# A change to a kernel

A Trainium2 kernel in Tile. Each change is traced through the code before it is run; then its result is given, and at the end why.

## The inputs

The reference program's inputs, by name, type and shape:

~~~text
L0_attn_x: float32 [1, 2048, 256]
L0_attn_w_qkv: float32 [768, 256]
L0_attn_w_out: float32 [256, 256]
L0_ffn_rg_w: float32 [16, 256]
L0_ffn_ru_w: float32 [16, 256]
L0_ffn_extra_scale: float32 [16]
L0_ffn_extra_bias: float32 [16]
L0_ffn_Wg: float32 [16, 176, 256]
L0_ffn_Wu: float32 [16, 176, 256]
L0_ffn_Wd: float32 [16, 256, 176]
L0_ffn_Sg: float32 [352, 256]
L0_ffn_Su: float32 [352, 256]
L0_ffn_Sd: float32 [256, 352]
L0_c: float32 [1, 256]
L0_wmod: float32 [256, 1536]
~~~

## The kernel

This version passes the check below.

~~~python
from contextlib import ExitStack
import concourse.bass as bass
import concourse.tile as tile
from concourse import mybir
from concourse.masks import make_identity
from concourse._compat import with_exitstack
F32 = mybir.dt.float32
BF16 = mybir.dt.bfloat16
I32 = mybir.dt.int32
AF = mybir.ActivationFunctionType
ALU = mybir.AluOpType
AX = mybir.AxisListType
PSUM = bass.MemoryType.PSUM
DRAM = bass.MemoryType.DRAM
P = 128
E = 256
KC = E // P
HD = 16
W = 64
TB = 512
NT = TB // P
NEG = -1.0e30
LOW = -3.0e38
EPS = 1e-5
@with_exitstack
def adaln_block_kernel(
    ctx: ExitStack,
    tc: tile.TileContext,
    x: bass.AP,
    w_qkv_t: bass.AP,
    w_out_t: bass.AP,
    w_router_t: bass.AP,
    extra_scale: bass.AP,
    extra_bias: bass.AP,
    w_gu_t: bass.AP,
    w_down_t: bass.AP,
    s_gate_t: bass.AP,
    s_up_t: bass.AP,
    s_down_t: bass.AP,
    c: bass.AP,
    w_mod: bass.AP,
    out: bass.AP,
):
    nc = tc.nc
    S = x.shape[0]
    NB = S // TB
    NE = extra_scale.shape[1]
    TOPK = 4
    DI = w_gu_t.shape[2] // 2
    DH = DI // 2
    SH = s_gate_t.shape[1]
    SJ = -(-SH // P)
    RS = S + P
    NBLK = S * TOPK // P + NE - 1
    RW = E + NE + 4
    NA = 2
    BIG = 65536.0
    assert RS * (NE + 1) < BIG and NBLK <= P
    const = ctx.enter_context(tc.tile_pool(name="const", bufs=1))
    keep = ctx.enter_context(tc.tile_pool(name="keep", bufs=1))
    dram = ctx.enter_context(tc.tile_pool(name="dram", bufs=1, space=DRAM))
    xs = []
    for b in range(NB):
        xs.append(keep.tile([P, NT, E], F32, tag=f"x{b}", name=f"x{b}"))
    x_v = x.rearrange("(b t p) d -> b p t d", p=P, t=NT)
    out_v = out.rearrange("(b t p) d -> b p t d", p=P, t=NT)
    c_sb = const.tile([P, KC], F32, name="c_sb")
    wqkv = const.tile([P, KC, 3 * E], F32, name="wqkv")
    wo = const.tile([P, KC, E], F32, name="wo")
    wr = const.tile([P, KC, 2 * NE], F32, name="wr")
    scale_b = const.tile([P, NE], F32, name="scale_b")
    bias_b = const.tile([P, NE], F32, name="bias_b")
    wd = const.tile([DH, 2, NE, E], F32, name="wd")
    sg = const.tile([P, KC, SH], F32, name="sg")
    su = const.tile([P, KC, SH], F32, name="su")
    sd = const.tile([P, SJ, E], F32, name="sd")
    wgu = const.tile([P, KC, NE, 2 * DI], F32, name="wgu")
    flat = wgu[:, :, :, :].rearrange("p k e n -> p (k e n)")
    used = 0
    def ring(count, size):
        nonlocal used
        first, used = used, used + count * size
        assert used <= KC * NE * 2 * DI
        i = 0
        while True:
            at = first + i % count * size
            yield flat[:, at : at + size]
            i += 1
    q_ring = ring(2, KC * TB * 2)
    k_ring = ring(2, KC * (W + TB))
    v_ring = {"ve": ring(9, E), "vo": ring(8, E)}
    def rows(w):
        return w.rearrange("(k p) n -> p k n", p=P)
    ident = const.tile([P, P], F32, name="ident")
    make_identity(nc, ident)
    eps_b = const.tile([P, 1], F32, name="eps_b")
    nc.vector.memset(eps_b, EPS)
    parity = const.tile([P, 2], F32, name="parity")
    by_parity = ident[:, :].rearrange("p (a t d) -> p t a d", t=2, d=HD)
    for par in range(2):
        nc.vector.tensor_reduce(parity[:, par : par + 1], by_parity[:, par], AX.XY, ALU.add)
    nc.vector.tensor_scalar(parity, parity, HD**-0.5, None, ALU.mult)
    mask = const.tile([P, 4, 2 * W], BF16, name="mask")
    mask0 = const.tile([P, 4, 2 * W], BF16, name="mask0")
    nc.gpsimd.memset(mask[0:W], 0.0)
    nc.gpsimd.affine_select(
        out=mask[0:W], in_=mask[0:W], compare_op=ALU.is_ge, fill=NEG, base=0,
        pattern=[[0, 4], [1, 2 * W]], channel_multiplier=-1,
    )
    nc.gpsimd.affine_select(
        out=mask[0:W], in_=mask[0:W], compare_op=ALU.is_ge, fill=NEG, base=W,
        pattern=[[0, 4], [-1, 2 * W]], channel_multiplier=1,
    )
    nc.vector.tensor_copy(mask[W:P], mask[0:W])
    nc.vector.tensor_copy(mask0, mask)
    nc.vector.memset(mask0[:, 0, 0:W], NEG)
    ident_b = const.tile([P, P], BF16, name="ident_b")
    nc.vector.tensor_copy(ident_b, ident)
    of_head = const.tile([P, 2], F32, name="of_head")
    nc.vector.memset(of_head, 0.0)
    for h in range(2):
        nc.vector.memset(of_head[W * h : W * h + W, h : h + 1], 1.0)
    before = const.tile([P, P], BF16, name="before")
    nc.gpsimd.memset(before, 1.0)
    nc.gpsimd.affine_select(
        out=before, in_=before, compare_op=ALU.is_gt, fill=0.0, base=0,
        pattern=[[1, P]], channel_multiplier=-1,
    )
    ones_b = const.tile([P, P], BF16, name="ones_b")
    nc.vector.memset(ones_b, 1.0)
    token = const.tile([P, S // P], I32, name="token")
    nc.gpsimd.iota(token, pattern=[[TB, NB], [1, NT]], base=0, channel_multiplier=NT)
    first_i = const.tile([P, NE], I32, name="first_i")
    nc.gpsimd.iota(first_i, pattern=[[-RS, NE]], base=int(BIG), channel_multiplier=0)
    first = const.tile([P, NE], F32, name="first")
    nc.vector.tensor_copy(first, first_i)
    step_i = const.tile([P, S // P], I32, name="step_i")
    nc.gpsimd.iota(step_i, pattern=[[P, S // P]], base=0, channel_multiplier=0)
    step = const.tile([P, S // P], F32, name="step")
    nc.vector.tensor_copy(step, step_i)
    lane_i = const.tile([P, 1], I32, name="lane_i")
    nc.gpsimd.iota(lane_i, pattern=[[0, 1]], base=0, channel_multiplier=1)
    lane = const.tile([P, 1], F32, name="lane")
    nc.vector.tensor_copy(lane, lane_i)
    ones_e = const.tile([P, NE], F32, name="ones_e")
    nc.vector.memset(ones_e, 1.0)
    blank = const.tile([P, RW], F32, name="blank")
    nc.vector.memset(blank, 0.0)
    nc.gpsimd.iota(
        blank[:, E + NE :].bitcast(I32), pattern=[[0, RW - E - NE]], base=S, channel_multiplier=1
    )
    taken = const.tile([P, NE], BF16, name="taken")
    nc.vector.memset(taken, 0.0)
    mod = const.tile([P, 6, KC], F32, name="mod")
    hT = [keep.tile([P, KC, TB], F32, tag=f"hT{b}", name=f"hT{b}") for b in range(NB)]
    slots = dram.tile([RS * NE + P, RW], F32, name="slots")
    sums_of = [dram.tile([S + P, E], F32, name=f"sum{i}") for i in range(NA)]
    written = {"slots": []}
    def apart(ins, name):
        ins = getattr(ins, "ins", ins)
        tc.declare_no_dep(ins, group=name, reason="no two of these write one row")
        tc.add_to_no_dep_group(name, ins)
        written[name].append(ins)
    def behind(ins, name):
        ins = getattr(ins, "ins", ins)
        for w in written[name]:
            tc.add_manual_dep(
                ins, w.name,
                mybir.DependencyInfo(mybir.DependencyClass.Sync, mybir.DependencyReason.DATA),
                reason="it reads what these write",
            )
        written[name].clear()
    apart(nc.sync.dma_start(out=slots[RS * NE :, :], in_=blank), "slots")
    def sigmoid(pool, shape, src, tag):
        t = pool.tile(shape, F32, tag=tag, name=tag)
        nc.scalar.activation(t, src, AF.Exp, scale=-1.0)
        nc.vector.tensor_scalar(t, t, 1.0, None, ALU.add)
        nc.vector.reciprocal(t, t)
        return t
    def norm_t(pool, psum, xb, half, dst, xn=None):
        mv = pool.tile([P, NT, 2], F32, tag="mv", name="mv")
        rstd = pool.tile([P, NT], F32, tag="rstd", name="rstd")
        for t in range(NT):
            st = pool.tile([P, 6], F32, tag="st", name="st")
            nc.vector.bn_stats(st, xb[:, t, :])
            nc.vector.bn_aggr(mv[:, t, :], st)
        yield
        nc.scalar.activation(rstd, mv[:, :, 1], AF.Sqrt, bias=eps_b[:, 0:1])
        nc.vector.reciprocal(rstd, rstd)
        if xn is None:
            xn = pool.tile([P, NT, E], F32, tag="xn", name="xn", bufs=1)
        for t in range(NT):
            nc.vector.tensor_scalar(
                xn[:, t, :], xb[:, t, :], mv[:, t, 0:1], rstd[:, t : t + 1],
                ALU.subtract, ALU.mult,
            )
        for k in range(KC):
            yield
            ps = psum.tile([P, NT, P], F32, tag="mm", name="ps_xt")
            for t in range(NT):
                nc.tensor.transpose(ps[:, t, :], xn[:, t, k * P : (k + 1) * P], ident)
            nc.scalar.activation(
                dst[:, k, :], ps[:, :, :].rearrange("p t q -> p (t q)"), AF.Identity,
                bias=mod[:, 3 * half, k : k + 1], scale=mod[:, 3 * half + 1, k : k + 1],
            )
    wmod_v = rows(w_mod)
    wmod = [
        hT[1][:, :, :],
        hT[2][:, :, :].rearrange("p k n -> p (k n)").unsqueeze(1),
        hT[3][:, :, :].rearrange("p k n -> p (k n)").unsqueeze(1),
    ]
    nc.sync.dma_start(out=c_sb, in_=c)
    nc.sync.dma_start(out=xs[0], in_=x_v[0])
    nc.sync.dma_start(out=wmod[0], in_=wmod_v[:, :, 0 : 2 * E])
    nc.sync.dma_start(out=wqkv, in_=rows(w_qkv_t))
    for k in range(KC):
        nc.sync.dma_start(out=wmod[1 + k], in_=wmod_v[:, k : k + 1, 2 * E :])
    nc.sync.dma_start(out=wo, in_=rows(w_out_t))
    nc.sync.dma_start(out=sd[:, 0 : SH // P, :], in_=s_down_t[0 : SH // P * P].rearrange(
        "(j p) n -> p j n", p=P
    ))
    if SH % P:
        nc.sync.dma_start(out=sd[0 : SH % P, SH // P, :], in_=s_down_t[SH // P * P : SH])
    for b in range(1, NB):
        nc.sync.dma_start(out=xs[b], in_=x_v[b])
    nc.sync.dma_start(out=wr, in_=rows(w_router_t))
    nc.sync.dma_start(out=scale_b, in_=extra_scale.to_broadcast([P, NE]))
    nc.sync.dma_start(out=bias_b, in_=extra_bias.to_broadcast([P, NE]))
    nc.sync.dma_start(out=sg, in_=rows(s_gate_t))
    nc.sync.dma_start(out=su, in_=rows(s_up_t))
    nc.sync.dma_start(out=wd, in_=w_down_t)
    for acc in sums_of:
        nc.sync.dma_start(
            out=acc[:, :].rearrange("(n p) e -> p n e", p=P),
            in_=blank[:, 0:E].unsqueeze(1).to_broadcast([P, S // P + 1, E]),
        )
    sc = sigmoid(const, [P, KC], c_sb, "sc")
    nc.vector.tensor_tensor(sc, sc, c_sb, ALU.mult)
    gate = const.tile([P, 2, E], F32, name="gate")
    def wmod_at(v, k):
        if v < 2:
            return wmod[0][:, k, v * E : (v + 1) * E]
        return wmod[1 + k][:, 0, (v - 2) * E : (v - 1) * E]
    def shift_scale(psum, half):
        ps = psum.tile([P, 2, KC], F32, tag="mm", name="ps_mod")
        for i in range(2):
            for m in range(KC):
                for k in range(KC):
                    nc.tensor.matmul(
                        ps[:, i, m : m + 1],
                        lhsT=wmod_at(3 * half + i, k)[:, m * P : (m + 1) * P],
                        rhs=sc[:, k : k + 1],
                        start=(k == 0), stop=(k == KC - 1),
                    )
        nc.vector.tensor_copy(mod[:, 3 * half, :], ps[:, 0, :])
        nc.vector.tensor_scalar(mod[:, 3 * half + 1, :], ps[:, 1, :], 1.0, None, ALU.add)
    def gates(pool, psum):
        shift_scale(psum, 1)
        yield
        sc_rows = pool.tile([P, KC, P], F32, tag="part", name="sc_rows")
        nc.vector.tensor_copy(sc_rows, sc[:, :].unsqueeze(2).to_broadcast([P, KC, P]))
        ps = psum.tile([P, 2, E], F32, tag="mm", name="ps_gate")
        for half in range(2):
            for k in range(KC):
                nc.tensor.matmul(
                    ps[:, half, :], lhsT=sc_rows[:, k, :], rhs=wmod_at(3 * half + 2, k),
                    start=(k == 0), stop=(k == KC - 1),
                )
        nc.vector.tensor_copy(gate, ps)
        yield
        size = pool.tile([P, 2, E], F32, tag="sm", name="size", bufs=4)
        nc.vector.scalar_tensor_tensor(size, gate, -1.0, gate, ALU.mult, ALU.max)
        nc.vector.tensor_scalar(size, size, 0.25, None, ALU.max)
        nc.vector.tensor_scalar(gate, gate, 0.0, 2.0, ALU.is_ge, ALU.mult)
        nc.vector.scalar_tensor_tensor(gate, gate, -1.0, size, ALU.add, ALU.mult)
        yield
        g = gate[:, 0:1, :].to_broadcast([P, KC, E])
        nc.vector.tensor_tensor(wo, wo, g, ALU.mult)
        yield
        for j in range(SJ):
            w = sd[0 : min(P, SH - j * P), j, :]
            nc.gpsimd.tensor_tensor(w, w, gate[0 : w.shape[0], 1, :], ALU.mult)
    with ExitStack() as actx:
        wa = actx.enter_context(tc.tile_pool(name="wa", bufs=2))
        ps_mm = actx.enter_context(tc.tile_pool(name="ps_mm", bufs=2, space=PSUM))
        ps_s = actx.enter_context(tc.tile_pool(name="ps_s", bufs=5, space=PSUM))
        wr_ = actx.enter_context(tc.tile_pool(name="wr_", bufs=2))
        ps_av = actx.enter_context(tc.tile_pool(name="ps_av", bufs=1, space=PSUM))
        k_before = None
        ve_next = next(v_ring["ve"])
        nc.vector.memset(ve_next[0:W], 0.0)
        def front(b):
            nonlocal k_before, ve_next
            yield from norm_t(wa, ps_mm, xs[b], 0, hT[b])
            qz = next(q_ring).rearrange("p (k n h q) -> p k n h q", k=KC, h=2, q=W)
            kT = next(k_ring).rearrange("p (k n) -> p k n", k=KC)
            for m in range(KC):
                yield
                ps = ps_mm.tile([P, TB], F32, tag="mm", name="ps_q")
                for k in range(KC):
                    nc.tensor.matmul(
                        ps, lhsT=wqkv[:, k, m * P : (m + 1) * P], rhs=hT[b][:, k, :],
                        start=(k == 0), stop=(k == KC - 1),
                    )
                by_chunk = ps[:, :].rearrange("p (n q) -> p n q", q=W)
                nc.vector.tensor_scalar(qz[:, m, :, 0, :], by_chunk, parity[:, 0:1], None, ALU.mult)
                nc.scalar.mul(qz[:, m, :, 1, :], by_chunk, parity[:, 1:2])
            for m in range(KC):
                yield
                ps = ps_mm.tile([P, TB], F32, tag="mm", name="ps_k")
                for k in range(KC):
                    nc.tensor.matmul(
                        ps, lhsT=wqkv[:, k, E + m * P : E + (m + 1) * P], rhs=hT[b][:, k, :],
                        start=(k == 0), stop=(k == KC - 1),
                    )
                nc.scalar.copy(kT[:, m, W:], ps)
            if k_before is None:
                nc.vector.memset(kT[:, :, 0:W], 0.0)
            else:
                nc.vector.tensor_copy(kT[:, :, 0:W], k_before[:, :, TB:])
            k_before = kT
            window = []
            for t in range(NT):
                yield
                vo = next(v_ring["vo"])
                ve, ve_next = ve_next, next(v_ring["ve"])
                ps = ps_mm.tile([P, E], F32, tag="mm", name="ps_v")
                for k in range(KC):
                    nc.tensor.matmul(
                        ps, lhsT=hT[b][:, k, t * P : (t + 1) * P], rhs=wqkv[:, k, 2 * E :],
                        start=(k == 0), stop=(k == KC - 1),
                    )
                nc.scalar.copy(vo, ps)
                nc.vector.tensor_copy(ve[W:P], ps[0:W])
                nc.vector.tensor_copy(ve_next[0:W], ps[W:P])
                window += [ve, vo]
            heads[b] = qz, kT, window
        def shared(b, hidden, psum):
            hs = []
            for j in range(SJ):
                n = min(P, SH - j * P)
                h = hidden()
                hs.append(h)
                pg, pu = psum(), psum()
                for ps, w in ((pg, sg), (pu, su)):
                    for k in range(KC):
                        nc.tensor.matmul(
                            ps[0:n], lhsT=w[:, k, j * P : j * P + n], rhs=hT[b][:, k, :],
                            start=(k == 0), stop=(k == KC - 1),
                        )
                    yield
                nc.scalar.activation(h[0:n], pg[0:n], AF.Silu)
                nc.vector.tensor_tensor(h[0:n], h[0:n], pu[0:n], ALU.mult)
            for t in range(NT):
                ps = psum()[:, 0:E]
                for j in range(SJ):
                    n = min(P, SH - j * P)
                    nc.tensor.matmul(
                        ps, lhsT=hs[j][0:n, t * P : (t + 1) * P], rhs=sd[0:n, j, :],
                        start=(j == 0), stop=(j == SJ - 1),
                    )
                nc.vector.tensor_tensor(xs[b][:, t, :], ps, xs[b][:, t, :], ALU.add)
                yield
        UNITS = 4 * 2 * KC
        probs, sums, turned, scale, av, outs = {}, {}, {}, {}, {}, {}
        def where(u):
            b, v = divmod(u, UNITS)
            return b, v // (4 * KC), v // 4 % KC, v % 4
        def scores(u):
            b, half, m, r = where(u)
            qz, kT, _ = heads[b]
            hidden = mask0 if b == 0 and half == 0 else mask
            for i in range(2):
                s = ps_s.tile([P, 4, 2 * W], F32, tag="s", name="s")
                nc.tensor.matmul(s, lhsT=ident_b, rhs=hidden, start=True, stop=False)
                probs[u + i] = s
            for n in range(4):
                ch = 4 * half + n
                for i in range(2):
                    at = slice(32 * (r + i), 32 * (r + i) + 32)
                    nc.tensor.matmul(
                        probs[u + i][:, n, :],
                        lhsT=qz[at, m, ch].rearrange("p h q -> p (h q)"),
                        rhs=kT[at, m, ch * W : (ch + 2) * W],
                        start=False,
                        stop=(n == 3),
                    )
        def softmax(u):
            g, r = divmod(u, 4)
            s = probs[u]
            if r == 0:
                sums[g] = wa.tile([P, 4, 4], F32, tag="sum", name="sum")
            alone = r % 2 == 1
            top = wa.tile([P, 4], F32, tag="top", name="top", bufs=4)
            nc.vector.tensor_reduce(top, s, AX.X, ALU.max, negate=alone)
            sm = wa.tile([P, 4, 2 * W], F32, tag="sm", name="sm", bufs=4)
            probs[u] = sm
            if alone:
                for n in range(4):
                    nc.scalar.activation(
                        sm[:, n, :], s[:, n, :], AF.Exp, bias=top[:, n : n + 1],
                        accum_out=sums[g][:, n, r : r + 1],
                    )
                return
            nc.vector.tensor_tensor(
                sm, s, top[:, :].unsqueeze(2).to_broadcast([P, 4, 2 * W]), ALU.subtract
            )
            nc.scalar.activation(sm, sm, AF.Exp)
        def total(u):
            g, r = divmod(u, 4)
            if r % 2 == 0:
                nc.vector.tensor_reduce(sums[g][:, :, r], probs[u], AX.X, ALU.add)
        def turn_p(u):
            p = probs.pop(u)
            pt = ps_s.tile([P, 4, P], F32, tag="s", name="pt")
            for n in range(4):
                nc.tensor.transpose(pt[:, n, :], p[:, n, :], ident)
            turned[u] = wa.tile([P, 4, P], F32, tag="pT", name="pT", bufs=7)
            nc.scalar.copy(turned[u], pt)
        def spread(g):
            inv = wa.tile([P, 4 * 4], F32, tag="inv", name="inv")
            nc.vector.reciprocal(inv, sums.pop(g)[:, :, :].rearrange("p n r -> p (n r)"))
            wide = wa.tile([P, 4, 4, 2, HD], F32, tag="wide", name="wide", bufs=1)
            shape = [P, 4 * 4, 2, HD]
            nc.vector.tensor_tensor(
                wide[:, :, :, :, :].rearrange("p n r h d -> p (n r) h d"),
                inv[:, :].unsqueeze(2).unsqueeze(3).to_broadcast(shape),
                of_head[:, :].unsqueeze(1).unsqueeze(3).to_broadcast(shape),
                ALU.mult,
            )
            scale[g] = wide
        def turn_s(g):
            wide = scale[g]
            ps = ps_mm.tile([P, 4, P], F32, tag="mm", name="ps_i")
            for n in range(4):
                nc.tensor.transpose(
                    ps[:, n, :], wide[:, n].rearrange("p r h d -> p (r h d)"), ident
                )
            scale[g] = wa.tile([P, 4, P], F32, tag="by", name="by", bufs=1)
            nc.scalar.copy(scale[g], ps)
        def values(g):
            b, half, m, _ = where(4 * g)
            window = heads[b][2]
            av[g] = ps_av.tile([P, 4, P], F32, tag="av", name="av")
            for n in range(4):
                for r in range(4):
                    at = m * P + 32 * r
                    nc.tensor.matmul(
                        av[g][32 * r : 32 * r + 32, n, :],
                        lhsT=window[4 * half + n][:, at : at + 32],
                        rhs=turned[4 * g + r][:, n, :],
                        start=True, stop=True,
                    )
        def heads_out(g):
            b, half, m, _ = where(4 * g)
            if half == 0 and m == 0:
                outs[b] = wa.tile([P, KC, TB], F32, tag="oT", name="oT")
            prod = wa.tile([P, 4, 2, W], F32, tag="prod", name="prod", bufs=1)
            nc.vector.tensor_tensor(
                prod[:, :, :, :].rearrange("p n h q -> p n (h q)"), av.pop(g), scale.pop(g),
                ALU.mult,
            )
            dst = outs[b][:, m, half * 4 * W : (half + 1) * 4 * W]
            nc.vector.tensor_tensor(
                dst.rearrange("p (n q) -> p n q", q=W), prod[:, :, 0, :], prod[:, :, 1, :],
                ALU.add,
            )
        def back(b):
            oT = outs.pop(b)
            for t2 in range(NT // 2):
                ps = ps_mm.tile([P, 2, E], F32, tag="mm", name="ps_a")
                for t in range(2):
                    at = (2 * t2 + t) * P
                    for k in range(KC):
                        nc.tensor.matmul(
                            ps[:, t, :], lhsT=oT[:, k, at : at + P], rhs=wo[:, k, :],
                            start=(k == 0), stop=(k == KC - 1),
                        )
                at = slice(2 * t2, 2 * t2 + 2)
                nc.vector.tensor_tensor(xs[b][:, at, :], ps, xs[b][:, at, :], ALU.add)
            yield
            row = wr_.tile([P, NT, RW], F32, tag="row", name="row")
            nc.gpsimd.tensor_copy(
                row[:, :, E + NE :].bitcast(I32),
                token[:, b * NT : (b + 1) * NT].unsqueeze(2).to_broadcast([P, NT, RW - E - NE]),
            )
            yield from norm_t(wa, ps_mm, xs[b], 1, hT[b], row[:, :, 0:E])
            yield
            ps = ps_mm.tile([P, NT, 2, NE], F32, tag="mm", name="ps_r")
            for t in range(NT):
                for k in range(KC):
                    nc.tensor.matmul(
                        ps[:, t].rearrange("p g e -> p (g e)"),
                        lhsT=hT[b][:, k, t * P : (t + 1) * P], rhs=wr[:, k, :],
                        start=(k == 0), stop=(k == KC - 1),
                    )
            gu = wa.tile([P, NT, 2, NE], F32, tag="gu", name="gu")
            nc.vector.tensor_copy(gu, ps)
            shape = [P, NT, NE]
            sr = sigmoid(wa, shape, gu[:, :, 0, :], "sr")
            nc.vector.tensor_tensor(sr, sr, gu[:, :, 0, :], ALU.mult)
            nc.vector.tensor_tensor(sr, sr, gu[:, :, 1, :], ALU.mult)
            nc.scalar.activation(sr, sr, AF.Abs)
            yield
            stat = wa.tile([P, 2, NT], F32, tag="stat", name="stat")
            nc.vector.tensor_reduce(stat[:, 0, :], sr, AX.X, ALU.max)
            nc.vector.tensor_tensor(
                sr, sr, stat[:, 0, :].unsqueeze(2).to_broadcast(shape), ALU.subtract
            )
            nc.scalar.activation(sr, sr, AF.Exp)
            yield
            nc.vector.tensor_reduce(stat[:, 1, :], sr, AX.X, ALU.add)
            nc.vector.reciprocal(stat[:, 1, :], stat[:, 1, :])
            nc.vector.tensor_tensor(
                sr, sr, stat[:, 1, :].unsqueeze(2).to_broadcast(shape), ALU.mult
            )
            biased = wa.tile([P, NT, NE + 8], F32, tag="biased", name="biased")
            nc.vector.memset(biased[:, :, NE:], LOW)
            nc.vector.tensor_tensor(
                biased[:, :, 0:NE], sr, bias_b[:, :].unsqueeze(1).to_broadcast(shape), ALU.add
            )
            top8 = wa.tile([P, NT, 8], F32, tag="top8", name="top8")
            found = wa.tile([P, NT, NE + 8], F32, tag="found", name="found")
            for t in range(NT):
                nc.vector.max(out=top8[:, t, :], in_=biased[:, t, 0:NE])
            nc.vector.memset(top8[:, :, TOPK:], LOW)
            for t in range(NT):
                nc.vector.match_replace(
                    out=found[:, t, :], in_to_replace=top8[:, t, :], in_values=biased[:, t, :],
                    imm_value=-LOW,
                )
            yield
            chosen = wa.tile([P, NT, NE], BF16, tag="chosen", name="chosen")
            nc.vector.tensor_tensor(
                chosen, found[:, :, 0:NE], biased[:, :, 0:NE], ALU.not_equal
            )
            tiles = wa.tile([P, NT, NE], BF16, tag="tiles", name="tiles")
            nc.vector.tensor_copy(tiles[:, 0, :], taken)
            for t in range(1, NT):
                nc.vector.tensor_tensor(
                    tiles[:, t, :], tiles[:, t - 1, :], chosen[:, t - 1, :], ALU.add
                )
            nc.vector.tensor_tensor(taken, tiles[:, NT - 1, :], chosen[:, NT - 1, :], ALU.add)
            nc.vector.tensor_tensor(
                sr, sr, scale_b[:, :].unsqueeze(1).to_broadcast(shape), ALU.mult
            )
            nc.vector.tensor_scalar(sr, sr, 1.0, None, ALU.add)
            yield
            ps = ps_mm.tile([P, NT, NE], F32, tag="mm", name="ps_p")
            nc.tensor.matmul(ps, lhsT=before, rhs=chosen, start=True, stop=False)
            nc.tensor.matmul(ps, lhsT=ones_b, rhs=tiles, start=False, stop=True)
            key = wa.tile([P, NT, NE], F32, tag="key", name="key")
            nc.vector.tensor_tensor(
                key, first[:, :].unsqueeze(1).to_broadcast(shape), ps, ALU.subtract
            )
            nc.vector.tensor_tensor(key, key, chosen, ALU.mult)
            keys = wa.tile([P, NT, 8], F32, tag="keys", name="keys")
            for t in range(NT):
                nc.vector.max(out=keys[:, t, :], in_=key[:, t, :])
            at = wr_.tile([P, NT, TOPK], I32, tag="at", name="at", bufs=2)
            nc.vector.tensor_scalar(at, keys[:, :, 0:TOPK], -1.0, BIG, ALU.mult, ALU.add)
            nc.vector.tensor_tensor(row[:, :, E : E + NE], sr, chosen, ALU.mult)
            sends.extend((at, row, t, i) for i in range(TOPK) for t in range(NT))
        sends = []
        def send(paced):
            at, row, t, i = sends.pop(0)
            if paced:
                pause = wa.tile([P, 1024], BF16, tag="pause", name="pause", bufs=1)
                nc.gpsimd.memset(pause, 0.0)
                nc.gpsimd.tensor_copy(row[:, t % 2 :: 2, RW - 1], pause[:, 0 : NT // 2])
            ins = nc.gpsimd.indirect_dma_start(
                out=slots[:, :],
                out_offset=bass.IndirectOffsetOnAxis(ap=at[:, t, i : i + 1], axis=0),
                in_=row[:, t, :],
                in_offset=None,
                bounds_check=RS * NE - 1,
            )
            apart(ins, "slots")
        heads = {}
        shift_scale(ps_mm, 0)
        for _ in front(0):
            pass
        last = NB * UNITS
        scores(0)
        softmax(0)
        softmax(1)
        nexts, ends = iter(()), gates(wa, ps_mm)
        for u in range(last + 3):
            if u % UNITS == 0 and u // UNITS + 1 < NB:
                nexts = front(u // UNITS + 1)
            if u % 2 == 0 and u + 2 < last:
                if (u + 2) % UNITS == 0:
                    for _ in nexts:
                        pass
                scores(u + 2)
            if u + 2 < last:
                softmax(u + 2)
            if u < last:
                total(u)
                turn_p(u)
            g, r = divmod(u, 4)
            if r == 3 and u < last:
                spread(g)
            if r == 0 and g > 0:
                turn_s(g - 1)
            if r == 1 and g > 0:
                values(g - 1)
            if r == 2 and g > 0:
                heads_out(g - 1)
                if g % (UNITS // 4) == 0:
                    for _ in ends:
                        pass
                    ends = back(g // (UNITS // 4) - 1)
            next(nexts, None)
            for _ in range(2 if r == 3 else 1):
                next(ends, None)
            for _ in range(min(len(sends), 2 if r == 3 else 1)):
                send(True)
        nc.sync.dma_start(out=wgu, in_=w_gu_t.rearrange("(k p) e n -> p k e n", p=P))
        def beside():
            for b in range(NB - 1):
                yield from shared(
                    b,
                    lambda: wa.tile([P, TB], F32, tag="pT", name="hs", bufs=7),
                    lambda: ps_s.tile([P, TB], F32, tag="s", name="pz"),
                )
        side = beside()
        for _ in ends:
            next(side, None)
            next(side, None)
            for _ in range(min(len(sends), 2)):
                send(True)
        while sends:
            next(side, None)
            send(False)
        ps = ps_mm.tile([P, NE], F32, tag="mm", name="ps_n")
        nc.tensor.matmul(ps, lhsT=ones_b, rhs=taken, start=True, stop=True)
        count = wa.tile([P, NE], F32, tag="count", name="count")
        nc.vector.tensor_copy(count, ps)
        fill_at = const.tile([P, NE], I32, name="fill_at")
        nc.vector.tensor_copy(fill_at, count)
        more = wa.tile([P, NE, S // P], F32, tag="more", name="more")
        wide = [P, NE, S // P]
        nc.vector.tensor_tensor(
            more, count[:, :].unsqueeze(2).to_broadcast(wide),
            step[:, :].unsqueeze(1).to_broadcast(wide), ALU.is_gt,
        )
        blocks = wa.tile([P, NE], F32, tag="blocks", name="blocks")
        nc.vector.tensor_reduce(blocks, more, AX.X, ALU.add)
        end = wa.tile([P, NE], F32, tag="end", name="end")
        nc.vector.tensor_tensor_scan(end, ones_e, blocks, 0.0, ALU.mult, ALU.add)
        past = wa.tile([P, NE], F32, tag="past", name="past")
        nc.vector.tensor_scalar(past, end, lane[:, 0:1], None, ALU.is_le)
        of = wa.tile([P, 2], F32, tag="of", name="of")
        nc.vector.tensor_reduce(of[:, 0:1], past, AX.X, ALU.add)
        nc.vector.tensor_tensor(past, past, end, ALU.mult)
        nc.vector.tensor_reduce(of[:, 1:2], past, AX.X, ALU.max)
        nc.vector.tensor_tensor(of[:, 1:2], lane, of[:, 1:2], ALU.subtract)
        nc.vector.tensor_scalar(of[:, 1:2], of[:, 1:2], float(P), None, ALU.mult)
        begin = wa.tile([P, 1], F32, tag="begin", name="begin")
        nc.vector.tensor_scalar(begin, of[:, 0:1], float(RS), None, ALU.mult)
        nc.vector.tensor_tensor(of[:, 1:2], of[:, 1:2], begin, ALU.add)
        nc.vector.tensor_scalar(of[:, 1:2], of[:, 1:2], float(RS * NE), None, ALU.min)
        nc.vector.tensor_scalar(of[:, 0:1], of[:, 0:1], float(NE - 1), None, ALU.min)
        ps = ps_mm.tile([1, 2, P], F32, tag="mm", name="ps_b")
        for i in range(2):
            nc.tensor.matmul(ps[:, i, :], lhsT=of[:, i : i + 1], rhs=ident, start=True, stop=True)
        table = const.tile([1, 2, P], I32, name="table")
        nc.vector.tensor_copy(table, ps)
        for _ in side:
            pass
    with ExitStack() as fctx:
        wx = fctx.enter_context(tc.tile_pool(name="wx", bufs=16))
        wf = fctx.enter_context(tc.tile_pool(name="wf", bufs=3))
        wy = fctx.enter_context(tc.tile_pool(name="wy", bufs=4))
        ps_x = fctx.enter_context(tc.tile_pool(name="ps_x", bufs=2, space=PSUM))
        ps_g = fctx.enter_context(tc.tile_pool(name="ps_g", bufs=2, space=PSUM))
        ps_h = fctx.enter_context(tc.tile_pool(name="ps_h", bufs=2, space=PSUM))
        ps_y = fctx.enter_context(tc.tile_pool(name="ps_y", bufs=2, space=PSUM))
        def registers(engine, ap, high):
            return nc.values_load_multi_w_load_instructions(
                ap, engines=[engine], min_val=0, max_val=high,
                skip_runtime_bounds_check_because="counts and minima keep them in range",
            )[1]
        SPE, PEE = mybir.EngineType.SP, mybir.EngineType.PE
        for e0 in range(0, NE, 4):
            ends = registers(SPE, fill_at[0:1, e0 : e0 + 4], S)
            for i in range(4):
                ins = nc.sync.dma_start(
                    out=slots[bass.ds(ends[i] + (e0 + i) * RS, P), :], in_=blank
                )
                apart(ins, "slots")
        rows_at, column_of, expert_of, xr, by, xT, h, hT2 = {}, {}, {}, {}, {}, {}, {}, {}
        def load(b):
            if b % 4 == 0:
                n = min(4, NBLK - b)
                for i, v in enumerate(registers(SPE, table[:, 1, b : b + n], RS * NE)):
                    rows_at[b + i] = v
                for i, v in enumerate(registers(SPE, table[:, 0, b : b + n], NE - 1)):
                    column_of[b + i] = v + E
            xr[b] = wx.tile([P, RW], F32, tag="xr", name="xr")
            ins = nc.sync.dma_start(out=xr[b], in_=slots[bass.ds(rows_at[b], P), :])
            behind(ins, "slots")
            by[b] = wx.tile([P, 1], F32, tag="by", name="by")
            nc.sync.dma_start(
                out=by[b], in_=slots[bass.ds(rows_at[b], P), bass.ds(column_of[b], 1)]
            )
        def turn(b):
            ps = ps_x.tile([P, KC, P], F32, tag="x", name="px")
            for k in range(KC):
                nc.tensor.transpose(ps[:, k, :], xr[b][:, k * P : (k + 1) * P], ident)
            xT[b] = wf.tile([P, KC, P], F32, tag="xT", name="xT")
            nc.scalar.activation(
                xT[b][:, 0, :], ps[:, 0, :], AF.Identity,
                bias=mod[:, 3, 0:1], scale=mod[:, 4, 0:1],
            )
            nc.vector.tensor_scalar(
                xT[b][:, 1, :], ps[:, 1, :], mod[:, 4, 1:2], mod[:, 3, 1:2], ALU.mult, ALU.add
            )
        def up(b):
            if b % 4 == 0:
                n = min(4, NBLK - b)
                for i, v in enumerate(registers(PEE, table[:, 0, b : b + n], NE - 1)):
                    expert_of[b + i] = v
            e = expert_of[b]
            ps = ps_g.tile([P, 2 * DI], F32, tag="g", name="pgu")
            for k in range(KC):
                nc.tensor.matmul(
                    ps, lhsT=xT[b][:, k, :],
                    rhs=wgu[:, k, bass.ds(e, 1), :].rearrange("p e n -> p (e n)"),
                    start=(k == 0), stop=(k == KC - 1),
                )
            h[b] = wf.tile([P, DI], F32, tag="h", name="h")
            nc.scalar.activation(h[b], ps[:, 0:DI], AF.Silu)
            nc.vector.scalar_tensor_tensor(
                h[b], h[b], by[b][:, 0:1], ps[:, DI:], ALU.mult, ALU.mult
            )
        def turn_h(b):
            ps = ps_h.tile([DH, 2, P], F32, tag="h", name="ph")
            for c2 in range(2):
                nc.tensor.transpose(ps[:, c2, :], h[b][:, c2 * DH : (c2 + 1) * DH], ident)
            hT2[b] = wf.tile([DH, 2, P], F32, tag="hT2", name="hT2")
            nc.vector.tensor_copy(hT2[b], ps)
        def down(b):
            e = expert_of[b]
            ps = ps_y.tile([P, E], F32, tag="y", name="py")
            for c2 in range(2):
                nc.tensor.matmul(
                    ps, lhsT=hT2[b][:, c2, :],
                    rhs=wd[:, c2, bass.ds(e, 1), :].rearrange("p e n -> p (e n)"),
                    start=(c2 == 0), stop=(c2 == 1),
                )
            y = wy.tile([P, E], F32, tag="y", name="y")
            nc.vector.tensor_tensor(y, ps, gate[:, 1, :], ALU.mult)
            nc.gpsimd.indirect_dma_start(
                out=sums_of[b % NA][:, :],
                out_offset=bass.IndirectOffsetOnAxis(
                    ap=xr[b][:, E + NE : E + NE + 1].bitcast(I32), axis=0
                ),
                in_=y,
                in_offset=None,
                bounds_check=S + P - 1,
                compute_op=ALU.add,
            )
        AHEAD = 10
        for b in range(AHEAD):
            load(b)
        for _ in shared(
            NB - 1,
            lambda: wf.tile([P, TB], F32, tag="hs", name="hs"),
            lambda: ps_g.tile([P, TB], F32, tag="g", name="pz"),
        ):
            pass
        for b in range(NBLK + 3):
            if b + AHEAD < NBLK:
                load(b + AHEAD)
            if b < NBLK:
                turn(b)
            if 1 <= b <= NBLK:
                up(b - 1)
            if 2 <= b <= NBLK + 1:
                turn_h(b - 2)
            if 3 <= b:
                down(b - 3)
        got_of = {}
        for i in range(NBLK - NA, NBLK):
            for b in range(NB):
                got = wy.tile([P, NT, E], F32, tag="got", name="got", bufs=8)
                queue = nc.sync if b % 2 == 0 else nc.scalar
                queue.dma_start(
                    out=got,
                    in_=sums_of[i % NA][b * TB : (b + 1) * TB, :].rearrange(
                        "(p t) e -> p t e", t=NT
                    ),
                )
                got_of[i % NA, b] = got
        for i in range(NBLK - NA, NBLK):
            for b in range(NB):
                nc.vector.tensor_tensor(xs[b], xs[b], got_of[i % NA, b], ALU.add)
                if i == NBLK - 1:
                    queue = nc.sync if b % 2 == 0 else nc.scalar
                    queue.dma_start(out=out_v[b], in_=xs[b])
def kernel(**inputs):
    import numpy as np
    import concourse.bacc as bacc
    from concourse.bass_utils import run_bass_kernel_spmd
    a = {k: np.asarray(v) for k, v in inputs.items()}
    down = a["L0_ffn_Wd"].transpose(0, 2, 1)
    by_half = down.reshape(down.shape[0], 2, -1, E)
    laid = {
        "x": a["L0_attn_x"].reshape(-1, E),
        "w_qkv_t": a["L0_attn_w_qkv"].T,
        "w_out_t": a["L0_attn_w_out"].T,
        "w_router_t": np.concatenate([a["L0_ffn_rg_w"], a["L0_ffn_ru_w"]]).T,
        "extra_scale": a["L0_ffn_extra_scale"].reshape(1, -1),
        "extra_bias": a["L0_ffn_extra_bias"].reshape(1, -1),
        "w_gu_t": np.concatenate([a["L0_ffn_Wg"], a["L0_ffn_Wu"]], axis=1).transpose(2, 0, 1),
        "w_down_t": by_half.transpose(2, 1, 0, 3),
        "s_gate_t": a["L0_ffn_Sg"].T,
        "s_up_t": a["L0_ffn_Su"].T,
        "s_down_t": a["L0_ffn_Sd"].T,
        "c": a["L0_c"].reshape(-1, P).T,
        "w_mod": a["L0_wmod"],
    }
    nc = bacc.Bacc("TRN2", target_bir_lowering=False, num_devices=1)
    arrays, args = {}, {}
    for name, v in laid.items():
        v = np.ascontiguousarray(v)
        arrays[f"in_{name}"] = v
        args[name] = nc.dram_tensor(
            f"in_{name}", v.shape, mybir.dt.from_np(v.dtype), kind="ExternalInput"
        ).ap()
    shape = laid["x"].shape
    args["out"] = nc.dram_tensor("out_x", shape, F32, kind="ExternalOutput").ap()
    with tile.TileContext(nc) as tc:
        adaln_block_kernel(tc, **args)
    r = run_bass_kernel_spmd(nc, [arrays], core_ids=[0])
    return r.results[0]["out_x"].reshape(a["L0_attn_x"].shape)
~~~

## The check

Each version is built for the chip and then run in the instruction-level simulator with its race detector on. The run must end, and the outputs must be finite and agree with the reference within bounds. A version can fail by a data race, a semaphore race, a deadlock, NaN or inf, wrong values, a read of memory that it has not written, or a refusal by the build. The simulator fills memory that was never written with NaN and refuses most reads of bytes that still belong to an earlier tile. Tile gives a tile its slot at its first write; tiles of one tag take their slots in the order in which the code first writes them, while other ready work may be reordered; a deadlock over slots is found when the kernel is built.

## Change 1, to the kernel above

~~~diff
--- before.py
+++ after.py
@@ -331,8 +331,8 @@
                         start=(k == 0), stop=(k == KC - 1),
                     )
                 nc.scalar.copy(vo, ps)
-                nc.vector.tensor_copy(ve[W:P], ps[0:W])
-                nc.vector.tensor_copy(ve_next[0:W], ps[W:P])
+                nc.gpsimd.tensor_copy(ve[W:P], vo[0:W])
+                nc.gpsimd.tensor_copy(ve_next[0:W], vo[W:P])
                 window += [ve, vo]
             heads[b] = qz, kT, window
         def shared(b, hidden, psum):
@@ -560,14 +560,10 @@
             at = wr_.tile([P, NT, TOPK], I32, tag="at", name="at", bufs=2)
             nc.vector.tensor_scalar(at, keys[:, :, 0:TOPK], -1.0, BIG, ALU.mult, ALU.add)
             nc.vector.tensor_tensor(row[:, :, E : E + NE], sr, chosen, ALU.mult)
-            sends.extend((at, row, t, i) for i in range(TOPK) for t in range(NT))
-        sends = []
-        def send(paced):
+            later.append([(at, row, t, i) for i in range(TOPK) for t in range(NT)])
+        later, sends = [], []
+        def send():
             at, row, t, i = sends.pop(0)
-            if paced:
-                pause = wa.tile([P, 1024], BF16, tag="pause", name="pause", bufs=1)
-                nc.gpsimd.memset(pause, 0.0)
-                nc.gpsimd.tensor_copy(row[:, t % 2 :: 2, RW - 1], pause[:, 0 : NT // 2])
             ins = nc.gpsimd.indirect_dma_start(
                 out=slots[:, :],
                 out_offset=bass.IndirectOffsetOnAxis(ap=at[:, t, i : i + 1], axis=0),
@@ -577,6 +573,8 @@
             )
             apart(ins, "slots")
         heads = {}
+        pool_order = ctx.enter_context(ExitStack())
+        pool_order.enter_context(tc.manual_schedule(engines={mybir.EngineType.Pool}))
         shift_scale(ps_mm, 0)
         for _ in front(0):
             pass
@@ -614,8 +612,11 @@
             next(nexts, None)
             for _ in range(2 if r == 3 else 1):
                 next(ends, None)
+            if later and u % UNITS == 0:
+                sends.extend(later.pop(0))
             for _ in range(min(len(sends), 2 if r == 3 else 1)):
-                send(True)
+                send()
+        pool_order.close()
         nc.sync.dma_start(out=wgu, in_=w_gu_t.rearrange("(k p) e n -> p k e n", p=P))
         def beside():
             for b in range(NB - 1):
@@ -628,11 +629,13 @@
         for _ in ends:
             next(side, None)
             next(side, None)
+            if later:
+                sends.extend(later.pop(0))
             for _ in range(min(len(sends), 2)):
-                send(True)
+                send()
         while sends:
             next(side, None)
-            send(False)
+            send()
         ps = ps_mm.tile([P, NE], F32, tag="mm", name="ps_n")
         nc.tensor.matmul(ps, lhsT=ones_b, rhs=taken, start=True, stop=True)
         count = wa.tile([P, NE], F32, tag="count", name="count")
~~~

### Trace

1. The diff, hunk by hunk.
 - Hunk 1 (`front`): the `ve[W:P]` and `ve_next[0:W]` copies move from VectorE reading PSUM `ps` to GpSimd reading SBUF `vo`. It touches the `v_ring` regions inside `wgu`.
 - Hunk 2 (`back`, `send`): `sends.extend` becomes `later.append([...])`, a list of 16 entries. The `pause` tile, its memset and the rewrite of column `RW - 1` go. `send` loses its argument.
 - Hunk 3: `manual_schedule` for Pool opens before `shift_scale(ps_mm, 0)`.
 - Hunk 4 (main loop): `if later and u % UNITS == 0: sends.extend(later.pop(0))`. `pool_order.close()` follows the loop.
 - Hunk 5 (tail): the same pop inside `for _ in ends:`, then `while sends:` with `send()`.

2. Hunk 1, operands. The Trainium skill's PSUM page forbids GpSimd any PSUM operand. Does either new copy have one? The sources are `vo[0:W]` and `vo[W:P]`, and `vo` is `flat[:, at : at + size]` of `wgu`, a const SBUF tile. Both destinations are views of the same tile. Shapes are 64 partitions by 256 F32 on both sides. No PSUM operand is left.

3. Hunk 1, ordering. The bytes read come from `nc.scalar.copy(vo, ps)`, directly above, on all 128 partitions. GpSimd cores are not ordered against each other from one Pool instruction to the next. Does the second copy read what the first wrote? The first writes `ve`, the second reads `vo` and writes `ve_next`. The ve ring has 9 entries, so consecutive ones are distinct regions, and the vo ring is a third area. The reads depend on ScalarE only, a dependency that Tile tracks with a semaphore. The `ve_next[0:W]` memset for the first window stays on VectorE.

4. Ring reuse. Each block takes 4 `vo` and 4 `ve_next`. With 8 vo entries, block 2 reuses block 0's. The last readers of block 0 are the `values` matmuls for groups 0 to 3, traced by u = 17. `front(2)` begins at u = 16, but its `vo` writes come after its norm, q and k stages: three yields in the norm, two for q, two for k, then one per t. The first v write is therefore the eighth `next`, u = 23. The old readers precede it in code order.

5. Hunk 3. Could Pool in code order form a wait cycle? Pool work in the region is row token copies, the `sd` scaling, the v copies and the sends. Each waits on something traced earlier, so code order is itself a valid order for them. No cycle appears in the printed lines. The internals of `manual_schedule` are not printed.

6. Hunk 2, removed pause. Column `RW - 1` was rewritten from zeros only for pacing. All of `row[:, :, E + NE :]` still receives the token value from the `nc.gpsimd.tensor_copy` in `back`, and the down stage indexes with column `E + NE`. No consumer needs the removed write.

7. Hunk 4, by hand. `UNITS = 4 * 2 * KC = 16`. `hT[3]` is used, so NB is at least 4; take NB = 4, so `last = 64` and u runs 0 to 66. `ends = back(g // 4 - 1)` is assigned at r = 2 with g % 4 == 0: back(0) at u = 18, back(1) at 34, back(2) at 50, back(3) at 66.
 Yields in `back`: one after the projection, three in `norm_t` (one plus KC), one before `ps_r`, one after Abs, one after Exp, one after `match_replace`, one before `ps_p`. That is nine, so the tenth `next` reaches the `later.append`.
 For back(0): u = 18 gives 1, u = 19 gives 3, 20 gives 4, 21 gives 5, 22 gives 6, 23 gives 8, 24 gives 9, 25 gives 10. Block 0 is appended at u = 25.
 It is popped at u = 32. Sends per four units are 1+1+1+2 = 5, so 16 sends end at u = 44.

8. Do the delayed sends collide with slot reuse? `row` and `at` have bufs=2. `row` of block 2 is first written after back(2)'s first yield, at u = 51, and block 0's sends were traced by u = 44. The `row` of block 3 is first written in the tail, and block 1's sends run u = 48 to 60. Allocation closes.

9. Block 2: appended at u = 57, popped at u = 64. Units 64, 65 and 66 have r = 0, 1, 2 and send one each, leaving 13. Back(3) has had one `next`, at u = 66.

10. Hunk 5, the last trip. Does block 3 ever leave `later`? Nine nexts remain for back(3): eight stop at a yield and run the loop body, and the ninth runs from the last yield (before `ps_p`) through `later.append([...])` and ends the generator. A `for` does not run its body on that one.
 During the eight bodies `later` is empty, since block 2 was popped at u = 64. Bodies send 2 each, so the 13 left are gone after seven.
 After the `for`, `later` holds block 3's list and `sends` is empty. `while sends:` tests only `sends`, so it makes zero trips. No later line reads `later`. In the old code `sends.extend` stood inside `back`, so the final `while` drained all 16. Block 3's 16 indirect DMAs, 128 rows each, are never issued. A larger NB changes nothing, as the last append always happens on the generator's end.

11. Consequence. `taken` already includes block 3: `nc.vector.tensor_tensor(taken, tiles[:, NT - 1, :], ...)` runs in back(3). So `count`, `fill_at` and `table` count its 512 * 4 = 2048 assignments. The blanks start at `ends[i] + (e0 + i) * RS`, beyond the rows that block 3 should fill. Each chosen expert keeps a gap between block 2's last row and the blanks.
 Nothing else writes `slots` there: the early blank covers only `slots[RS * NE :, :]`.

12. Who reads the gap? `load(b)` copies `slots[bass.ds(rows_at[b], P), :]` into `xr[b]`, and the table covers every tile up to the count. Its wait through `behind` covers only DMAs that exist, so it is met and no hang follows. The bytes were never written and the simulator holds NaN there. They are what `load` reads for `xr`, which feeds `nc.tensor.transpose(ps[:, k, :], xr[b]...)`, and for `by[b]`, the routing weight. The token column is also garbage as an index, but that scatter comes only in `down`, after transpose and up.

13. Weighing. The copies, rings, Pool order and slots close. The missing final pop is certain on every schedule. It is a read of unwritten DRAM by its cause, but a plain DMA carries the fill on as data, so it most likely shows as NaN on the way through the expert stage. Class G is the near alternative, if the read itself is reported. The forecast is a failure by NaN.

Verdict before the run: it produces NaN or inf (chance of passing: 3 in 100).

### Result

The version produced NaN or inf.

~~~text
NonfiniteError: slots_138 has 5244 nan elements, 14.84375%
~~~

## Trying a fix

Step 10 found this: block 3's list stays in `later`. The message's 5244 over 14.84375% gives 35328 elements, one 128-row read of `slots` with `RW` 276 (`NE` 16); 5244 is 19 unwritten rows. Emptying `later` before `while sends:` covers the append that ends the generator.

~~~diff
--- before.py
+++ after.py
@@ -634,4 +634,6 @@
             for _ in range(min(len(sends), 2)):
                 send()
+        while later:
+            sends.extend(later.pop(0))
         while sends:
             next(side, None)
~~~

Every list left in `later` now reaches `sends` before the drain, so block 3's 16 scatters are issued and registered by `apart` before any `load`. They wait on `at` and `row` through Tile, as before. No tile is added, and block 3's two-buffer slots are still held legally, since block 1's sends end at u = 60. The remaining risk is a race or wrong values in the moved copies, hidden by the early NaN; it looks small. Chance of passing: 92 in 100.

The patched version passed the check.

The run confirms that the list left in `later` was the fault, and that no second fault that the check sees lay behind the NaN; the patched version was not run on a chip. The patch cures the fault: the missing scatters are issued, and the moved copies, the Pool order and the delayed sends all stay. Its only new waits are those that come with the 16 scatters, since the first `load` now waits for them through `behind`, and it gives up nothing. A drain on `while sends or later:` with the pop inside would also do.

## Why change 1 failed

A queue that a generator fills on the step that ends it must be drained after the generator ends, because a `for` runs no body on the `next` that ends it. The code decides this. Before the change `sends.extend(...)` stood inside `back`, so the unchanged `while sends:` saw the last append.

By the code a chip would be harmed too: those rows hold old DRAM contents, used as activations, routing weights and scatter indices. Not run.

The trace in hindsight. Step 10 decided it, with steps 11 and 12 carrying the lost sends to the unwritten rows. Its counts recompute: 13 sends left, eight bodies, none for the append.

Step 4 is false: "the eighth `next`, u = 23". Seven yields precede the v loop and its own is the eighth, so the first v write runs on the ninth `next`, at u = 24. The closure stands.

Step 13 is false in place: "a plain DMA carries the fill on as data, so it most likely shows as NaN on the way through the expert stage". The message names `slots` itself.

Step 7 guessed NB = 4, and step 10 shows that the loss does not depend on it. Step 5 rested on the unprinted `manual_schedule`; the patched version keeps it and passed, so it formed no deadlock in this build.

To carry over. When a generator's output moves from a direct `extend` to a second queue popped in the body of the loop that drives it, check what pops an item appended on the step that exhausts the generator, and whether the final drain empties both queues.
